# A change to a kernel

A Trainium2 kernel in Tile for eight cores. Each change is traced through the code before it is run; then its result is given, and at the end why.

## The inputs

From the reference program:

~~~python
kernel_name = 'mk_conv_preact_d1_conv_nhwc192_6e5b9d'
~~~

The reference program's inputs, by name, type and shape, before any split over the cores:

~~~text
x: bfloat16 [4, 256, 256, 192]
L0_conv_Wq: bfloat16 [192, 192]
L0_conv_bq: bfloat16 [192]
L0_conv_Wk: bfloat16 [192, 192]
L0_conv_bk: bfloat16 [192]
L0_conv_Wv: bfloat16 [192, 192]
L0_conv_bv: bfloat16 [192]
L0_conv_Wo: bfloat16 [192, 192]
L0_conv_bo: bfloat16 [192]
L0_conv_rel_table: bfloat16 [6, 15, 15]
~~~

## The kernel

This version passes the check below. Lines that stand in the diff are not repeated here, as marked.

~~~python
import ml_dtypes
import numpy as np
from concourse import bass, mybir
from concourse.kernels.custom_comms.operand import get_peer_info
from concourse.libnrt import PhysicalAddress, logical_to_physical_core_id
BF = mybir.dt.bfloat16
F32 = mybir.dt.float32
ET = mybir.EngineType
ACTF = mybir.ActivationFunctionType
# ... lines 10 to 17 stand in the diff
    return {}
def rank_pa(arm, r):
    return PhysicalAddress.from_phys(logical_to_physical_core_id(arm.logical - arm.logical % 8 + r))
def row_parts(i0, base, nxt):
    if i0 < 3:
        return [(base + 8 * i0 + 4, 0, 8)]
    return [(base + 28, 0, 4), (nxt, 64, 4)]
def host_consts():
# ... lines 26 to 32 stand in the diff
    vm = np.zeros((128, 96), np.float32)
    for h in range(3):
        vm[(p % 64) // 16 == h, h * 32:(h + 1) * 32] = 1
    c["vmask"] = vm
    c["gsel"] = (p96[:, None] // 6 == np.arange(16)[None]).astype(np.float32)
    c["gselT"] = np.ascontiguousarray(c["gsel"].T)
    t = np.arange(64)
    j, i = t // 8, t % 8
    kn = np.arange(16)
    j2, i2 = kn // 4, kn % 4
    mrow = ((i[:, None] < 4) != (i2[None] < 2)) * -1e30
    mcol = ((j[:, None] < 4) != (j2[None] < 2)) * -1e30
    mr = np.tile(mrow, (2, 6))
    mc = np.tile(mcol, (2, 6))
    mc[:64] = 0
    c["mcol"] = mc.astype(bf)
    tab = np.zeros((8, 128, 96), np.float32)
    tab[7] = mr
    c["mrow"] = tab.astype(bf)
    return c
def kernel(tc, ins, outs):
    nc = tc.nc
    out = outs[0]
    x = ins["x"]
    W = {n: ins["L0_conv_W" + n] for n in "qkvo"}
    B = {n: ins["L0_conv_b" + n] for n in "qkvo"}
    rel = ins["L0_conv_rel_table"]
    hc = {k: nc.inline_tensor(v, name="c_" + k) for k, v in host_consts().items()}
    pid = nc.partition_id()
    is0 = pid == 0
    with (
# ... lines 64 to 75 stand in the diff
        gselT = cp.tile([16, 96], F32, name="gselT")
        mcol = cp.tile([128, 96], BF, name="mcol")
# ... lines 78 to 84 stand in the diff
            t = xp.tile([128, 8, 192], BF, name="xg", tag="xg")
            xg[G] = t
            for r0, lo, n in row_parts(i0, pid * 32, ((pid + 1) % 8) * 32):
                xr = x[b, bass.ds(r0, n)]
                m = n * 16
                tf = t[:].rearrange("p j c -> p (j c)")
                if hf == 0:
                    eng.dma_start(out=tf[lo:lo + m], in_=xr[:, 4:132, :].rearrange("i (w j) c -> w i (j c)", j=8))
                else:
# ... lines 94 to 102 stand in the diff
        for k, n in enumerate("qkvo"):
            nc.scalar.dma_start(out=wraw[:, :, k, :], in_=W[n].rearrange("(c p) d -> p c d", p=96))
        braw = cp.tile([96, 3, 2], BF, name="braw")
        for k, n in enumerate("qkv"):
            nc.scalar.dma_start(out=braw[:, k, :], in_=B[n].rearrange("(c p) -> p c", p=96), allow_slow_non_contiguous=True)
        woA = cp.tile([97, 192], BF, name="woA")
        nc.scalar.dma_start(out=woA[96:97, :], in_=B["o"].rearrange("(o d) -> o d", o=1))
        nc.vector.tensor_copy(out=woA[0:96, :], in_=wraw[:, 0, 3, :])
        woB = wraw[:, 1, 3, :]
        ball = cp.tile([96, 3, 2], F32, name="ball")
        nc.vector.tensor_scalar(out=ball[:, 0, :], in0=braw[:, 0, :], scalar1=SCALE, scalar2=None, op0=ALU.mult)
        nc.vector.tensor_copy(out=ball[:, 1:3, :], in_=braw[:, 1:3, :])
        brev = cp.tile([64, 6, 16], BF, name="brev")
        for j in range(8):
            for kk in range(2):
                nc.scalar.dma_start(
                    out=brev[j * 8:(j + 1) * 8, :, kk * 8:(kk + 1) * 8],
                    in_=bass.AP(rel[:].tensor, rel[:].offset + (kk + 6) * 15 + j, [[15, 8], [225, 6], [1, 8]]),
                    allow_slow_non_contiguous=True)
        bias = cp.tile([64, 6, 16], BF, name="bias")
        for kn in range(16):
            j2, i2 = divmod(kn, 4)
            kr = 15 - (i2 * 4 + j2)
            nc.gpsimd.tensor_copy(out=bias[:, :, kn:kn + 1], in_=brev[:, :, kr:kr + 1])
        bps = sp.tile([128, 512], F32, name="bps", tag="sm")
        for w2 in range(2):
            nc.tensor.matmul(out=bps[64 * w2:64 * w2 + 64, 0:96], lhsT=ident[0:64, 0:64],
                             rhs=bias[:].rearrange("p h k -> p (h k)"), start=True, stop=True)
        bias2 = cp.tile([128, 96], BF, name="bias2")
        nc.vector.tensor_copy(out=bias2[:], in_=bps[:, 0:96])
        qT = [cp.tile([96, 2, 16, 64], BF, name=f"qT{i}") for i in range(2)]
# ... lines 134 to 140 stand in the diff
            nc.vector.memset(aT[i][96:97, 0], 1.0)
        osb = [cp.tile([128, 1536], BF, name=f"osb{i}") for i in range(2)]
# ... lines 143 to 217 stand in the diff
                                     start=(m == 0 and c == 0), stop=(m == 5 and c == 1), skip_group_check=True)
            bb = wp.tile([96, 6], F32, name="bb", tag="bb")
            nc.vector.tensor_reduce(out=bb[:], in_=pb[0:96, 0:12].rearrange("p (m u) -> p m u", u=2), axis=AX.X, op=ALU.add)
# ... lines 221 to 325 stand in the diff
            for arm in tc.SwitchCoreId([ET.Pool], n=128):
                r = arm.logical % 8
# ... lines 328 to 340 stand in the diff
                        cc.wait_inc(cred, 1, block_collective=True)
                    cc.remote_dma(L[:, r - 1], osb[G % 2][:], remote_sem=recv, pid=info.peer_pid,
                                  routing_id=info.peer_routing_id, dma_engine_mask=info.peer_dma_mask)
        def stores(G):
# ... lines 345 to 383 stand in the diff
~~~

## The check

Each version is built for the chip and then run in the instruction-level simulator with its race detector on. The run must end, and the outputs must be finite and agree with the reference within bounds. A version can fail by a data race, a semaphore race, a deadlock, NaN or inf, wrong values, a read of memory that it has not written, or a refusal by the build. The simulator fills memory that was never written with NaN and refuses most reads of bytes that still belong to an earlier tile. Tile gives a tile its slot at its first write; tiles of one tag take their slots in the order in which the code first writes them, while other ready work may be reordered; a deadlock over slots is found when the kernel is built.

## Change 1, to the kernel above

~~~diff
--- before.py
+++ after.py
@@ -10,8 +10,8 @@
 ALU = mybir.AluOpType
 AX = mybir.AxisListType
 NB = 3
-LA = 9
-XB = 10
+LA = 11
+XB = 14
 NG = 32
 SCALE = 32.0 ** -0.5
 def input_shard_spec():
@@ -26,7 +26,8 @@
     bf = ml_dtypes.bfloat16
     c = {}
     c["ident"] = np.eye(128).astype(bf)
-    c["ones"] = np.ones((128, 1)).astype(bf)
+    c["ones"] = np.ones((128, 32)).astype(bf)
+    c["sel4"] = (np.arange(128)[:, None] % 32 == 0).astype(np.float32)
     p96 = np.arange(96)
     c["kmask"] = (p96[:, None] // 32 == np.arange(3)[None]).astype(np.float32)
     p = np.arange(128)
@@ -64,12 +65,12 @@
         tc.sbuf_pool(name="const", bufs=1) as cp,
         tc.sbuf_pool(name="x", bufs=XB) as xp,
         tc.sbuf_pool(name="work", bufs=2) as wp,
-        tc.psum_pool(name="big", bufs=2) as bigp,
         tc.psum_pool(name="gram", bufs=1) as gp,
-        tc.psum_pool(name="small", bufs=3) as sp,
+        tc.psum_pool(name="ps", bufs=7) as sp,
     ):
         ident = cp.tile([128, 128], BF, name="ident")
-        ones = cp.tile([128, 1], BF, name="ones")
+        ones = cp.tile([128, 32], BF, name="ones")
+        sel4 = cp.tile([128, 1], F32, name="sel4")
         kmask = cp.tile([96, 3], F32, name="kmask")
         vmask = cp.tile([128, 96], F32, name="vmask")
         gsel = cp.tile([96, 16], F32, name="gsel")
@@ -78,7 +79,7 @@
         mrow = cp.tile([128, 96], BF, name="mrow")
         nc.scalar.dma_start(out=ident[:], in_=hc["ident"][:, :])
         nc.scalar.dma_start(out=ones[:], in_=hc["ones"][:, :])
-        xg, xT, xd = {}, {}, {}
+        xg = {}
         def load(G, eng):
             b, g = divmod(G, 8)
             i0, hf = divmod(g, 2)
@@ -94,9 +95,9 @@
                     eng.dma_start(out=tf[lo:lo + m - n], in_=xr[:, 132:252, :].rearrange("i (w j) c -> w i (j c)", j=8))
                     eng.dma_start(out=tf[lo + m - n:lo + m, 0:768], in_=xr[:, 252:256, :].rearrange("i j c -> i (j c)"))
                     eng.dma_start(out=tf[lo + m - n:lo + m, 768:1536], in_=xr[:, 0:4, :].rearrange("i j c -> i (j c)"))
-        for G in range(8):
-            load(G, nc.sync if G % 2 == 0 else nc.scalar)
-        for t, n in ((kmask, "kmask"), (vmask, "vmask"), (gsel, "gsel"), (gselT, "gselT"), (mcol, "mcol")):
+        for G in range(XB):
+            load(G, nc.sync if G % 2 == 0 or G >= 8 else nc.scalar)
+        for t, n in ((kmask, "kmask"), (vmask, "vmask"), (sel4, "sel4"), (gsel, "gsel"), (gselT, "gselT"), (mcol, "mcol")):
             nc.scalar.dma_start(out=t[:], in_=hc[n][:, :])
         nc.sync.dma_start(out=mrow[:], in_=hc["mrow"][bass.ds(pid, 1)].rearrange("o p f -> (o p) f"))
         wraw = cp.tile([96, 2, 4, 192], BF, name="wraw")
@@ -134,7 +135,6 @@
         Kbd = [cp.tile([96, 2, 3, 256], BF, name=f"Kbd{i}") for i in range(2)]
         Vbd = [cp.tile([128, 16, 96], BF, name=f"Vbd{i}") for i in range(2)]
         P = [cp.tile([128, 8, 2, 64], BF, name=f"P{i}") for i in range(2)]
-        PT = [cp.tile([128, 8, 128], BF, name=f"PT{i}") for i in range(2)]
         aT = [cp.tile([97, 2, 1024], BF, name=f"aT{i}") for i in range(2)]
         for i in range(2):
             nc.vector.memset(P[i][:, :, :, 48:64], 0.0)
@@ -143,75 +143,69 @@
         land = [cp.tile([128, 7, 1536], BF, name=f"land{i}") for i in range(NB)]
         smine = [cp.tile([16, 4], F32, name=f"smine{i}") for i in range(4)]
         sall = [cp.tile([16, 8, 4], F32, name=f"sall{i}") for i in range(4)]
-        gram = {}
-        Wf, bvec = {}, {}
-        def phase1(G):
+        gram, Wf, bvec, xT, xd = {}, {}, {}, {}, {}
+        def bank(name):
+            return sp.tile([128, 512], F32, name=name, tag="ps")
+        def bankh(name):
+            return sp.tile([128, 1024], BF, name=name, tag="ps")
+        def gramsum(G):
             b, g = divmod(G, 8)
             if g == 0:
-                gram[b] = gp.tile([128, 2, 97], F32, name="gram", tag="gram")
+                gram[b] = gp.tile([128, 512], F32, name="gram", tag="gram")
             gm = gram[b]
             t = xg[G]
-            xT[G] = xp.tile([96, 2, 1024], BF, name="xT", tag="xT")
-            xd[G] = xp.tile([96, 2, 16, 16], BF, name="xd", tag="xd")
-            for c in range(2):
-                tp = sp.tile([128, 1024], BF, name="tp", tag="sm")
-                for j in range(8):
+            for j in range(8):
+                for c in range(2):
                     xc = t[:, j, c * 96:(c + 1) * 96]
-                    nc.tensor.transpose(out=tp[0:96, j * 128:(j + 1) * 128], in_=xc, identity=ident[:])
-                    first = g == 0 and j == 0 and c == 0
-                    last = g == 7 and j == 7 and c == 1
-                    nc.tensor.matmul(out=gm[0:96, c, 0:96], lhsT=xc, rhs=xc, start=first, stop=False, skip_group_check=True)
-                    nc.tensor.matmul(out=gm[0:96, c, 96:97], lhsT=xc, rhs=ones[:], start=False, stop=last, skip_group_check=True)
-                nc.scalar.activation(out=xT[G][:, c, :], in_=tp[0:96, :], func=ACTF.Copy)
-            m1 = wp.tile([96, 8, 128], BF, name="m1", tag="m1")
-            v = xT[G][:].rearrange("p c (j u f) -> p (c j) u f", u=2, f=128)
-            nc.vector.tensor_tensor(out=m1[:], in0=v[:, :, 0, :], in1=v[:, :, 1, :], op=ALU.max)
-            ni = 4 if g >= 6 else 8
-            mv = m1[:].rearrange("p cj (h w i u) -> p (cj h) w i u", w=16, u=2, i=ni // 2)
-            na = 32 // ni
-            for c in range(2):
-                nc.vector.tensor_tensor(out=xd[G][:, c].rearrange("p w (a i) -> p a w i", a=na),
-                                        in0=mv[:, c * na:(c + 1) * na, :, :, 0], in1=mv[:, c * na:(c + 1) * na, :, :, 1], op=ALU.max)
+                    nc.tensor.matmul(out=gm[0:96, c * 96:(c + 1) * 96], lhsT=xc, rhs=xc,
+                                     start=(g == 0 and j == 0 and c == 0), stop=False, skip_group_check=True)
+            for j in range(8):
+                q = j % 4
+                nc.tensor.matmul(out=gm[q * 32:q * 32 + 32, 192:384], lhsT=ones[:], rhs=t[:, j, :],
+                                 start=(g == 0 and j == 3), stop=(g == 7 and j >= 4), skip_group_check=True)
         def stats_send(cc, b):
             gm = gram[b]
             st = wp.tile([96, 4], F32, name="st", tag="st")
-            junk = wp.tile([96, 96], F32, name="junk", tag="junk", bufs=1)
-            for c in range(2):
-                nc.vector.tensor_copy(out=st[:, 2 * c:2 * c + 1], in_=gm[0:96, c, 96:97])
-                nc.vector.tensor_tensor(out=junk[:], in0=gm[0:96, c, 0:96], in1=ident[0:96, 0:96], op=ALU.mult)
-                nc.vector.tensor_reduce(out=st[:, 2 * c + 1:2 * c + 2], in_=junk[:], axis=AX.X, op=ALU.add)
-            ps = sp.tile([128, 512], F32, name="ps", tag="sm")
-            nc.tensor.matmul(out=ps[0:16, 0:4], lhsT=gsel[:], rhs=st[:], start=True, stop=True)
-            nc.vector.tensor_copy(out=smine[b][:], in_=ps[0:16, 0:4])
+            junk = wp.tile([96, 192], F32, name="junk", tag="junk", bufs=1)
+            srow = wp.tile([128, 192], F32, name="srow", tag="srow", bufs=1)
+            nc.vector.tensor_copy(out=srow[:], in_=gm[:, 192:384])
+            nc.vector.tensor_tensor(out=junk[:].rearrange("p (c f) -> p c f", c=2), in0=gm[0:96, 0:192].rearrange("p (c f) -> p c f", c=2),
+                                    in1=ident[0:96, 0:96].unsqueeze(1).to_broadcast([96, 2, 96]), op=ALU.mult)
+            nc.vector.tensor_reduce(out=st[:, 0:2], in_=junk[:].rearrange("p (c f) -> p c f", c=2), axis=AX.X, op=ALU.add)
+            ps = bank("ps")
+            for c in range(2):
+                nc.tensor.matmul(out=ps[0:96, c:c + 1], lhsT=srow[:, c * 96:(c + 1) * 96], rhs=sel4[:],
+                                 start=(c == 0), stop=(c == 1), skip_group_check=True)
+            nc.vector.tensor_copy(out=st[:, 2:4], in_=ps[0:96, 0:2])
+            nc.tensor.matmul(out=ps[0:16, 4:8], lhsT=gsel[:], rhs=st[:], start=True, stop=True, skip_group_check=True)
+            nc.vector.tensor_copy(out=smine[b][:], in_=ps[0:16, 4:8])
             cc.remote_dma_broadcast_einops(sall[b][:], smine[b][:], remote_sem=cc.sems[2 * NB + 1 + b], repeat="R p f -> S p R f")
             cc.wait_inc(cc.sems[2 * NB + 1 + b], 16, acquire=[sall[b][:]])
+        half = cp.tile([16, 2], F32, name="half")
+        nc.vector.memset(half[:], -0.5)
         def stats_fold(b):
-            tot = wp.tile([16, 2, 2], F32, name="tot", tag="tot")
-            nc.vector.tensor_reduce(out=tot[:].rearrange("p c s -> p (c s)"), in_=sall[b][:].rearrange("p r f -> p f r"), axis=AX.X, op=ALU.add)
+            mv = wp.tile([16, 4], F32, name="mv", tag="mv")
+            nc.vector.tensor_reduce(out=mv[:], in_=sall[b][:].rearrange("p r f -> p f r"), axis=AX.X, op=ALU.add)
             n = 6.0 * 65536.0
-            mv = wp.tile([16, 2, 2], F32, name="mv", tag="mv")
-            nc.vector.tensor_scalar(out=mv[:], in0=tot[:], scalar1=1.0 / n, scalar2=None, op0=ALU.mult)
-            rm = wp.tile([16, 2, 2], F32, name="rm", tag="rm")
+            rm = wp.tile([16, 4], F32, name="rm", tag="rm")
             msq = wp.tile([16, 2], F32, name="msq", tag="msq")
-            nc.vector.tensor_tensor(out=msq[:], in0=mv[:, :, 0], in1=mv[:, :, 0], op=ALU.mult)
-            nc.vector.tensor_tensor(out=msq[:], in0=mv[:, :, 1], in1=msq[:], op=ALU.subtract)
+            nc.vector.tensor_scalar(out=rm[:, 2:4], in0=mv[:, 2:4], scalar1=-1.0 / n, scalar2=None, op0=ALU.mult)
+            nc.vector.tensor_tensor(out=msq[:], in0=rm[:, 2:4], in1=rm[:, 2:4], op=ALU.mult)
+            nc.vector.scalar_tensor_tensor(out=msq[:], in0=mv[:, 0:2], scalar=1.0 / n, in1=msq[:], op0=ALU.mult, op1=ALU.subtract)
             nc.vector.tensor_scalar(out=msq[:], in0=msq[:], scalar1=0.0, scalar2=1e-5, op0=ALU.max, op1=ALU.add)
-            half = wp.tile([16, 2], F32, name="half", tag="half")
-            nc.vector.memset(half[:], -0.5)
-            nc.gpsimd.tensor_tensor(out=rm[:, :, 0], in0=msq[:], in1=half[:], op=ALU.pow)
-            nc.vector.tensor_scalar(out=rm[:, :, 1], in0=mv[:, :, 0], scalar1=-1.0, scalar2=None, op0=ALU.mult)
-            ps = sp.tile([128, 512], F32, name="ps2", tag="sm")
-            nc.tensor.matmul(out=ps[0:96, 0:4], lhsT=gselT[:], rhs=rm[:].rearrange("p c s -> p (c s)"), start=True, stop=True)
-            ch = wp.tile([96, 2, 2], F32, name="ch", tag="ch")
-            nc.vector.tensor_copy(out=ch[:].rearrange("p c s -> p (c s)"), in_=ps[0:96, 0:4])
+            nc.gpsimd.tensor_tensor(out=rm[:, 0:2], in0=msq[:], in1=half[:], op=ALU.pow)
+            ps = bank("ps2")
+            nc.tensor.matmul(out=ps[0:96, 0:4], lhsT=gselT[:], rhs=rm[:], start=True, stop=True)
+            ch = wp.tile([96, 4], F32, name="ch", tag="ch")
+            nc.vector.tensor_copy(out=ch[:], in_=ps[0:96, 0:4])
             wf = wp.tile([96, 2, 576], BF, name="wf", tag="wf")
             for c in range(2):
-                nc.vector.tensor_scalar(out=wf[:, c, 0:192], in0=wraw[:, c, 0, :], scalar1=ch[:, c, 0:1], scalar2=SCALE, op0=ALU.mult, op1=ALU.mult)
-                nc.vector.tensor_scalar(out=wf[:, c, 192:576], in0=wraw[:, c, 1:3, :].rearrange("p k d -> p (k d)"), scalar1=ch[:, c, 0:1], scalar2=None, op0=ALU.mult)
+                nc.vector.tensor_scalar(out=wf[:, c, 0:192], in0=wraw[:, c, 0, :], scalar1=ch[:, c:c + 1], scalar2=SCALE, op0=ALU.mult, op1=ALU.mult)
+                nc.vector.tensor_scalar(out=wf[:, c, 192:576], in0=wraw[:, c, 1:3, :].rearrange("p k d -> p (k d)"), scalar1=ch[:, c:c + 1], scalar2=None, op0=ALU.mult)
             hl = wp.tile([96, 2, 2], BF, name="hl", tag="hl")
-            nc.vector.tensor_copy(out=hl[:, :, 0], in_=ch[:, :, 1])
-            nc.vector.tensor_tensor(out=hl[:, :, 1], in0=ch[:, :, 1], in1=hl[:, :, 0], op=ALU.subtract)
-            pb = sp.tile([128, 512], F32, name="pb", tag="sm")
+            nc.vector.tensor_copy(out=hl[:, :, 0], in_=ch[:, 2:4])
+            nc.vector.tensor_tensor(out=hl[:, :, 1], in0=ch[:, 2:4], in1=hl[:, :, 0], op=ALU.subtract)
+            pb = bank("pb")
             for m in range(6):
                 for c in range(2):
                     nc.tensor.matmul(out=pb[0:96, 2 * m:2 * m + 2], lhsT=wf[:, c, m * 96:(m + 1) * 96], rhs=hl[:, c, :],
@@ -221,105 +215,146 @@
             bv = wp.tile([96, 6], F32, name="bv", tag="bv")
             nc.vector.tensor_tensor(out=bv[:], in0=bb[:], in1=ball[:].rearrange("p k c -> p (k c)"), op=ALU.add)
             Wf[b], bvec[b] = wf, bv
-        def stageA(G):
-            b = G // 8
-            u = G % 2
+        def nrow(G):
+            return 4 if G % 8 >= 6 else 8
+        def t_half(G, c):
+            if c == 0:
+                xT[G] = wp.tile([96, 2, 1024], BF, name="xT", tag="xT")
+                xd[G] = wp.tile([96, 2, 16, 16], BF, name="xd", tag="xd", bufs=3)
+            tp = bankh("tp")
+            for j in range(8):
+                nc.tensor.transpose(out=tp[0:96, j * 128:(j + 1) * 128], in_=xg[G][:, j, c * 96:(c + 1) * 96], identity=ident[:])
+            nc.scalar.activation(out=xT[G][:, c, :], in_=tp[0:96, :], func=ACTF.Copy)
+            ni = nrow(G)
+            na = 32 // ni
+            m1 = wp.tile([96, 4, 128], BF, name="m1", tag="m1")
+            v = xT[G][:, c].rearrange("p (j u f) -> p j u f", u=2, f=128)
+            nc.vector.tensor_tensor(out=m1[:], in0=v[:, :, 0, :], in1=v[:, :, 1, :], op=ALU.max)
+            mv = m1[:].rearrange("p j (h w i u) -> p (j h) w i u", w=16, u=2, i=ni // 2)
+            nc.vector.tensor_tensor(out=xd[G][:, c].rearrange("p w (a i) -> p a w i", a=na),
+                                    in0=mv[:, :, :, :, 0], in1=mv[:, :, :, :, 1], op=ALU.max)
+        def q_half(G, c, h):
+            b, u, ni = G // 8, G % 2, nrow(G)
             wf, bv = Wf[b], bvec[b]
-            for c in range(2):
-                qp = bigp.tile([128, 1024], F32, name="qp", tag="big")
-                for h in range(2):
-                    for k in range(2):
-                        nc.tensor.matmul(out=qp[0:96, h * 512:(h + 1) * 512], lhsT=wf[:, k, c * 96:(c + 1) * 96],
-                                         rhs=xT[G][:, k, h * 512:(h + 1) * 512], start=(k == 0), stop=(k == 1))
-                ni = 4 if G % 8 >= 6 else 8
-                nc.scalar.activation(out=qT[u][:, c].rearrange("p w (a i) -> p a w i", i=ni),
-                                     in_=qp[0:96, :].rearrange("p (a w i) -> p a w i", w=16, i=ni),
-                                     func=ACTF.Identity, bias=bv[:, c:c + 1])
-            kp = sp.tile([128, 2, 256], F32, name="kp", tag="sm")
+            qp = bank("qp")
+            for k in range(2):
+                nc.tensor.matmul(out=qp[0:96, :], lhsT=wf[:, k, c * 96:(c + 1) * 96],
+                                 rhs=xT[G][:, k, h * 512:(h + 1) * 512], start=(k == 0), stop=(k == 1))
+            na = 32 // ni
+            nc.scalar.activation(out=qT[u][:, c].rearrange("p w (a i) -> p a w i", i=ni)[:, h * na:(h + 1) * na],
+                                 in_=qp[0:96, :].rearrange("p (a w i) -> p a w i", w=16, i=ni),
+                                 func=ACTF.Identity, bias=bv[:, c:c + 1])
+        def keys(G):
+            b, u = G // 8, G % 2
+            wf, bv = Wf[b], bvec[b]
+            kp = bank("kp")
             for c in range(2):
                 for k in range(2):
-                    nc.tensor.matmul(out=kp[0:96, c, :], lhsT=wf[:, k, 192 + c * 96:192 + (c + 1) * 96],
+                    nc.tensor.matmul(out=kp[0:96, c * 256:(c + 1) * 256], lhsT=wf[:, k, 192 + c * 96:192 + (c + 1) * 96],
                                      rhs=xd[G][:, k].rearrange("p w k -> p (w k)"), start=(c == 0 and k == 0),
                                      stop=(c == 1 and k == 1), skip_group_check=True)
-            for c in range(2):
-                nc.vector.scalar_tensor_tensor(
-                    out=Kbd[u][:, c], in0=kp[0:96, c, :].unsqueeze(1).to_broadcast([96, 3, 256]), scalar=bv[:, 2 + c:3 + c],
-                    in1=kmask[:].unsqueeze(2).to_broadcast([96, 3, 256]), op0=ALU.add, op1=ALU.mult)
-            x4 = wp.tile([96, 32, 4, 16], BF, name="x4", tag="x4", bufs=1)
-            nc.vector.tensor_copy(out=x4[:], in_=xd[G][:].rearrange("p c w k -> p (c w) k").unsqueeze(2).to_broadcast([96, 32, 4, 16]))
-            for w4 in range(4):
-                vp = sp.tile([128, 512], F32, name="vp", tag="sm")
-                for w in range(4):
+            kT = wp.tile([96, 2, 256], BF, name="kT", tag="kT")
+            for c in range(2):
+                nc.scalar.activation(out=kT[:, c, :], in_=kp[0:96, c * 256:(c + 1) * 256], func=ACTF.Identity, bias=bv[:, 2 + c:3 + c])
+            for c in range(2):
+                nc.gpsimd.tensor_tensor(out=Kbd[u][:, c], in0=kT[:, c].unsqueeze(1).to_broadcast([96, 3, 256]),
+                                        in1=kmask[:].unsqueeze(2).to_broadcast([96, 3, 256]), op=ALU.mult)
+        x4s = {}
+        def x4copy(G):
+            x4s[G] = wp.tile([96, 32, 4, 16], BF, name="x4", tag="x4", bufs=1)
+            nc.vector.tensor_copy(out=x4s[G][:], in_=xd[G][:].rearrange("p c w k -> p (c w) k").unsqueeze(2).to_broadcast([96, 32, 4, 16]))
+        def vals(G, w4):
+            b, u = G // 8, G % 2
+            wf = Wf[b]
+            vp = bank("vp")
+            for w in range(4):
+                for k in range(2):
                     for c in range(2):
-                        for k in range(2):
-                            nc.tensor.matmul(
-                                out=vp[64 * c:64 * c + 64, w * 96:(w + 1) * 96],
-                                lhsT=x4[:, k * 16 + w4 * 4 + w].rearrange("p h k -> p (h k)"),
-                                rhs=wf[:, k, 384 + c * 96:384 + (c + 1) * 96],
-                                start=(w == 0 and k == 0), stop=(w == 3 and k == 1), skip_group_check=True)
-                nc.vector.tensor_tensor(out=Vbd[u][:, w4 * 4:w4 * 4 + 4, :], in0=vp[:, 0:384].rearrange("p (w d) -> p w d", d=96),
-                                        in1=vmask[:].unsqueeze(1).to_broadcast([128, 4, 96]), op=ALU.mult)
-        def stageB(G):
-            b, g = divmod(G, 8)
-            i0, hf = divmod(g, 2)
+                        nc.tensor.matmul(
+                            out=vp[64 * c:64 * c + 64, w * 96:(w + 1) * 96],
+                            lhsT=x4s[G][:, k * 16 + w4 * 4 + w].rearrange("p h k -> p (h k)"),
+                            rhs=wf[:, k, 384 + c * 96:384 + (c + 1) * 96],
+                            start=(w == 0 and k == 0), stop=(w == 3 and k == 1), skip_group_check=True)
+            nc.vector.tensor_tensor(out=Vbd[u][:, w4 * 4:w4 * 4 + 4, :], in0=vp[:, 0:384].rearrange("p (w d) -> p w d", d=96),
+                                    in1=vmask[:].unsqueeze(1).to_broadcast([128, 4, 96]), op=ALU.mult)
+        Ss = {}
+        def scores(G, s):
+            g = G % 8
             u = G % 2
-            bv = bvec[b]
-            for s in range(2):
-                S = sp.tile([128, 512], F32, name="S", tag="sm")
+            S = Ss[G, s] = bank("S")
+            for w2 in range(2):
+                lo, hi = 64 * w2, 64 * w2 + 64
+                nc.tensor.matmul(out=S[lo:hi, 0:384], lhsT=ident[:, lo:hi], rhs=bias2[:].unsqueeze(1).to_broadcast([128, 4, 96]),
+                                 start=True, stop=False, skip_group_check=True)
+            if g >= 6:
                 for w2 in range(2):
                     lo, hi = 64 * w2, 64 * w2 + 64
-                    nc.tensor.matmul(out=S[lo:hi, 0:384], lhsT=ident[:, lo:hi], rhs=bias2[:].unsqueeze(1).to_broadcast([128, 4, 96]),
-                                     start=True, stop=False, skip_group_check=True)
-                    if i0 == 3:
-                        nc.tensor.matmul(out=S[lo:hi, 0:384], lhsT=ident[:, lo:hi], rhs=mrow[:].unsqueeze(1).to_broadcast([128, 4, 96]),
-                                         start=False, stop=False, skip_group_check=True)
-                    if hf == 1 and s == 1:
-                        nc.tensor.matmul(out=S[lo:hi, 288:384], lhsT=ident[:, lo:hi], rhs=mcol[:],
-                                         start=False, stop=False, skip_group_check=True)
-                    for a in range(4):
-                        w = (s * 4 + a) * 2 + w2
-                        for c in range(2):
-                            nc.tensor.matmul(out=S[lo:hi, a * 96 + c * 48:a * 96 + c * 48 + 48], lhsT=qT[u][:, c, w, :],
-                                             rhs=Kbd[u][:, c, :, w * 16:(w + 1) * 16], start=False, stop=(a == 3 and c == 1),
-                                             skip_group_check=True)
-                nm = wp.tile([128, 24], BF, name="nm", tag="nm")
-                nc.vector.tensor_reduce(out=nm[:], in_=S[:, 0:384].rearrange("p (h k) -> p h k", k=16), axis=AX.X, op=ALU.max, negate=True)
+                    nc.tensor.matmul(out=S[lo:hi, 0:384], lhsT=ident[:, lo:hi], rhs=mrow[:].unsqueeze(1).to_broadcast([128, 4, 96]),
+                                     start=False, stop=False, skip_group_check=True)
+            if g % 2 == 1 and s == 1:
                 for w2 in range(2):
                     lo, hi = 64 * w2, 64 * w2 + 64
-                    nc.tensor.matmul(out=S[lo:hi, 0:384], lhsT=ident[:, lo:hi], rhs=nm[:].unsqueeze(2).to_broadcast([128, 24, 16]),
-                                     start=False, stop=True, skip_group_check=True)
-                Pv = P[u][:, s * 4:(s + 1) * 4, :, 0:48]
-                nc.scalar.activation(out=Pv, in_=S[:, 0:384].rearrange("p (a c f) -> p a c f", a=4, c=2), func=ACTF.Exp)
-            Ph = P[u][:, :, :, 0:48].rearrange("p a c (h k) -> p (a c) h k", k=16)
-            sm = wp.tile([128, 16, 3], F32, name="smt", tag="smt")
+                    nc.tensor.matmul(out=S[lo:hi, 288:384], lhsT=ident[:, lo:hi], rhs=mcol[:],
+                                     start=False, stop=False, skip_group_check=True)
+            for a in range(4):
+                for c in range(2):
+                    for w2 in range(2):
+                        lo, hi = 64 * w2, 64 * w2 + 64
+                        w = (s * 4 + a) * 2 + w2
+                        nc.tensor.matmul(out=S[lo:hi, a * 96 + c * 48:a * 96 + c * 48 + 48], lhsT=qT[u][:, c, w, :],
+                                         rhs=Kbd[u][:, c, :, w * 16:(w + 1) * 16], start=False, stop=(a == 3 and c == 1),
+                                         skip_group_check=True)
+            nm = wp.tile([128, 24], BF, name="nm", tag="nm")
+            nc.vector.tensor_reduce(out=nm[:], in_=S[:, 0:384].rearrange("p (h k) -> p h k", k=16), axis=AX.X, op=ALU.max, negate=True)
+            Ss[G, s, 1] = nm
+        def expo(G, s):
+            u = G % 2
+            S, nm = Ss[G, s], Ss[G, s, 1]
+            for w2 in range(2):
+                lo, hi = 64 * w2, 64 * w2 + 64
+                nc.tensor.matmul(out=S[lo:hi, 0:384], lhsT=ident[:, lo:hi], rhs=nm[:].unsqueeze(2).to_broadcast([128, 24, 16]),
+                                 start=False, stop=True, skip_group_check=True)
+            nc.scalar.activation(out=P[u][:, s * 4:(s + 1) * 4, :, 0:48], in_=S[:, 0:384].rearrange("p (a c f) -> p a c f", a=4, c=2), func=ACTF.Exp)
+        def norm(G, s):
+            u = G % 2
+            Ph = P[u][:, s * 4:(s + 1) * 4, :, 0:48].rearrange("p a c (h k) -> p (a c) h k", k=16)
+            sm = wp.tile([128, 8, 3], F32, name="smt", tag="smt")
             nc.vector.tensor_reduce(out=sm[:], in_=Ph, axis=AX.X, op=ALU.add)
-            rs = wp.tile([128, 16, 3], F32, name="rs", tag="rs")
+            rs = wp.tile([128, 8, 3], F32, name="rs", tag="rs")
             nc.vector.reciprocal(out=rs[:], in_=sm[:])
-            nc.gpsimd.tensor_tensor(out=Ph, in0=Ph, in1=rs[:].unsqueeze(3).to_broadcast([128, 16, 3, 16]), op=ALU.mult)
-            tp = sp.tile([128, 1024], BF, name="ptp", tag="sm")
+            nc.gpsimd.tensor_tensor(out=Ph, in0=Ph, in1=rs[:].unsqueeze(3).to_broadcast([128, 8, 3, 16]), op=ALU.mult)
+        PT = {}
+        def ptrans(G):
+            u = G % 2
+            tp = bankh("ptp")
             for a in range(8):
                 nc.tensor.transpose(out=tp[:, a * 128:(a + 1) * 128], in_=P[u][:, a].rearrange("p c f -> p (c f)"), identity=ident[:])
-            nc.vector.tensor_copy(out=PT[u][:].rearrange("p a f -> p (a f)"), in_=tp[:])
-            ap = [bigp.tile([128, 1024], F32, name="ap", tag="big") for _ in range(2)]
-            for w in range(16):
+            PT[G] = wp.tile([128, 8, 128], BF, name="PT", tag="PT")
+            nc.vector.tensor_copy(out=PT[G][:].rearrange("p a f -> p (a f)"), in_=tp[:])
+        def pv(G, s):
+            b, u, ni = G // 8, G % 2, nrow(G)
+            bv = bvec[b]
+            ap = [bank("ap") for _ in range(2)]
+            for wl in range(8):
+                w = s * 8 + wl
                 a, w2 = divmod(w, 2)
                 for c in range(2):
-                    nc.tensor.matmul(out=ap[c][0:96, w * 64:(w + 1) * 64], lhsT=Vbd[u][64 * c:64 * c + 64, w, :],
-                                     rhs=PT[u][64 * c:64 * c + 64, a, 64 * w2:64 * w2 + 64], start=True, stop=True)
-            for c in range(2):
-                ni = 4 if g >= 6 else 8
-                nc.scalar.activation(out=aT[u][0:96, c].rearrange("p (a w i) -> p a w i", w=16, i=ni),
-                                     in_=ap[c][0:96, :].rearrange("p (w a i) -> p a w i", w=16, i=ni), func=ACTF.Identity, bias=bv[:, 4 + c:5 + c])
-            for jj in range(4):
-                fp = sp.tile([128, 512], F32, name="fp", tag="sm")
-                for q in range(2):
-                    j = jj * 2 + q
-                    nc.tensor.matmul(out=fp[:, q * 192:(q + 1) * 192], lhsT=aT[u][0:97, 0, j * 128:(j + 1) * 128], rhs=woA[:],
-                                     start=(q == 0), stop=False, skip_group_check=True)
-                    nc.tensor.matmul(out=fp[:, q * 192:(q + 1) * 192], lhsT=aT[u][0:96, 1, j * 128:(j + 1) * 128], rhs=woB,
-                                     start=False, stop=(q == 1), skip_group_check=True)
-                nc.vector.tensor_tensor(out=osb[u][:, jj * 384:(jj + 1) * 384], in0=fp[:, 0:384],
-                                        in1=xg[G][:, jj * 2:jj * 2 + 2, :].rearrange("p j c -> p (j c)"), op=ALU.add)
+                    nc.tensor.matmul(out=ap[c][0:96, wl * 64:(wl + 1) * 64], lhsT=Vbd[u][64 * c:64 * c + 64, w, :],
+                                     rhs=PT[G][64 * c:64 * c + 64, a, 64 * w2:64 * w2 + 64], start=True, stop=True)
+            for c in range(2):
+                nc.scalar.activation(out=aT[u][0:96, c].rearrange("p (a w i) -> p a w i", w=16, i=ni)[:, :, s * 8:(s + 1) * 8, :],
+                                     in_=ap[c][0:96, :].rearrange("p (w a i) -> p a w i", w=8, i=ni), func=ACTF.Identity, bias=bv[:, 4 + c:5 + c])
+        def proj(G, jj):
+            u = G % 2
+            fp = bank("fp")
+            for q in range(2):
+                j = jj * 2 + q
+                nc.tensor.matmul(out=fp[:, q * 192:(q + 1) * 192], lhsT=aT[u][0:97, 0, j * 128:(j + 1) * 128], rhs=woA[:],
+                                 start=(q == 0), stop=False, skip_group_check=True)
+                nc.tensor.matmul(out=fp[:, q * 192:(q + 1) * 192], lhsT=aT[u][0:96, 1, j * 128:(j + 1) * 128], rhs=woB,
+                                 start=False, stop=(q == 1), skip_group_check=True)
+            nc.vector.tensor_tensor(out=osb[u][:, jj * 384:(jj + 1) * 384], in0=fp[:, 0:384],
+                                    in1=xg[G][:, jj * 2:jj * 2 + 2, :].rearrange("p j c -> p (j c)"), op=ALU.add)
         def send(cc, G):
             L = land[G % NB]
             recv, cred, cdone = cc.sems[G % NB], cc.sems[NB + G % NB], cc.sems[2 * NB]
@@ -328,13 +363,17 @@
                 if r == 0:
                     cc.wait_entry_barrier(synchronizes=[])
                     if G >= NB:
+                        if G > NB:
+                            cc.wait_inc(cdone, 7, block_collective=True)
                         for rr in range(1, 8):
                             info = get_peer_info(arm.pa, rank_pa(arm, rr))
                             m = 1 << (info.peer_dma_mask.bit_length() - 1)
                             cc.remote_sem_update(cred, pid=info.peer_pid, routing_id=info.peer_routing_id,
-                                                 dma_engine_mask=m, release=[L[:]])
+                                                 dma_engine_mask=m, release=[L[:]], local_sem=cdone)
                     tot = sum(get_peer_info(rank_pa(arm, rr), arm.pa).peer_dma_mask.bit_count() for rr in range(1, 8))
                     cc.wait_inc(recv, tot, acquire=[L[:]])
+                    if G == NG - 1:
+                        cc.wait_inc(cdone, 7, block_collective=True)
                 else:
                     info = get_peer_info(arm.pa, rank_pa(arm, 0))
                     if G >= NB:
@@ -345,39 +384,74 @@
             b, g = divmod(G, 8)
             i0, hf = divmod(g, 2)
             L, S = land[G % NB], osb[G % 2]
-            parts = [(r, S[:]) if r == 0 else (r, L[:, r - 1]) for r in range(8)]
-            for r, src in parts:
-                for row, lo, n in row_parts(i0, r * 32, ((r + 1) % 8) * 32):
+            def put(row, lo, n, src, nr):
+                m = n * 16
+                kw = dict(cond=is0, cond_hint=False)
+                if nr > 1:
+                    o = out[b, row:row + (nr - 1) * 32 + n]
+                    many = lambda c0, c1: bass.AP(o.tensor, o.offset + c0 * 192,
+                                                  [[8 * 192, (c1 - c0) // 8], [256 * 192, n], [32 * 256 * 192, nr], [1, 1536]])
+                    tail = lambda c0: bass.AP(o.tensor, o.offset + c0 * 192, [[256 * 192, n], [32 * 256 * 192, nr], [1, 768]])
+                else:
                     o = out[b, row:row + n]
-                    m = n * 16
-                    kw = dict(cond=is0, cond_hint=False)
-                    if hf == 0:
-                        nc.sync.dma_start(out=o[:, 4:132, :].rearrange("i (w j) c -> w i (j c)", j=8), in_=src[lo:lo + m, :], **kw)
-                    else:
-                        nc.sync.dma_start(out=o[:, 132:252, :].rearrange("i (w j) c -> w i (j c)", j=8),
-                                          in_=src[lo:lo + m - n, :], **kw)
-                        nc.sync.dma_start(out=o[:, 252:256, :].rearrange("i j c -> i (j c)"), in_=src[lo + m - n:lo + m, 0:768], **kw)
-                        nc.sync.dma_start(out=o[:, 0:4, :].rearrange("i j c -> i (j c)"), in_=src[lo + m - n:lo + m, 768:1536], **kw)
+                    many = lambda c0, c1: bass.AP(o.tensor, o.offset + c0 * 192, [[8 * 192, (c1 - c0) // 8], [256 * 192, n], [1, 1536]])
+                    tail = lambda c0: bass.AP(o.tensor, o.offset + c0 * 192, [[256 * 192, n], [1, 768]])
+                f = (lambda a, z, c0, c1: src[a:z, :, c0:c1]) if nr > 1 else (lambda a, z, c0, c1: src[a:z, c0:c1])
+                if hf == 0:
+                    nc.sync.dma_start(out=many(4, 132), in_=f(lo, lo + m, 0, 1536), **kw)
+                else:
+                    nc.sync.dma_start(out=many(132, 252), in_=f(lo, lo + m - n, 0, 1536), **kw)
+                    nc.sync.dma_start(out=tail(252), in_=f(lo + m - n, lo + m, 0, 768), **kw)
+                    nc.sync.dma_start(out=tail(0), in_=f(lo + m - n, lo + m, 768, 1536), **kw)
+            for row, lo, n in row_parts(i0, 0, 32):
+                put(row, lo, n, S[:], 1)
+            for k, (row, lo, n) in enumerate(row_parts(i0, 32, 64)):
+                if k == 0:
+                    put(row, lo, n, L[:], 7)
+                else:
+                    put(row, lo, n, L[:, 0:6], 6)
+                    put(0, lo, n, L[:, 6], 1)
         with tc.collective(replica_groups=[list(range(8))], shared_outs=[t[:] for t in land] + [t[:] for t in sall],
                            sems=2 * NB + 1 + 4) as cc:
-            for G in range(LA):
-                if G + 1 >= 8 and G + 1 < NG:
-                    load(G + 1, nc.sync)
-                phase1(G)
-                if G == 7:
-                    stats_send(cc, 0)
-                    stats_fold(0)
-            stageA(0)
-            for s in range(NG):
-                if s + LA + 1 < NG:
-                    load(s + LA + 1, nc.sync)
-                if s + LA < NG:
-                    phase1(s + LA)
-                    if (s + LA) % 8 == 7:
-                        stats_send(cc, (s + LA) // 8)
-                        stats_fold((s + LA) // 8)
-                if s + 1 < NG:
-                    stageA(s + 1)
-                stageB(s)
-                send(cc, s)
-                stores(s)
+            def on(f, G, *a):
+                if 0 <= G < NG:
+                    f(G, *a)
+            for s in range(-LA, NG):
+                if s >= 1:
+                    on(load, s + XB - 1, nc.sync)
+                S1, S2, S3 = s + 1, s + 2, s + 3
+                if s + LA >= 8 and (s + LA) % 8 == 0 and s + LA < NG + 8:
+                    stats_fold((s + LA) // 8 - 1)
+                on(scores, S1, 0)
+                on(scores, S1, 1)
+                on(ptrans, s)
+                on(x4copy, S1)
+                on(gramsum, s + LA)
+                if (s + LA) % 8 == 7 and s + LA < NG:
+                    stats_send(cc, (s + LA) // 8)
+                on(expo, S1, 0)
+                on(expo, S1, 1)
+                on(t_half, S3, 0)
+                on(norm, S1, 0)
+                on(norm, S1, 1)
+                on(pv, s, 0)
+                on(q_half, S2, 0, 0)
+                on(q_half, S2, 0, 1)
+                on(pv, s, 1)
+                on(vals, S1, 0)
+                on(vals, S1, 1)
+                on(vals, S1, 2)
+                on(vals, S1, 3)
+                on(proj, s, 0)
+                on(proj, s, 1)
+                on(keys, S2)
+                on(q_half, S2, 1, 0)
+                on(q_half, S2, 1, 1)
+                on(proj, s, 2)
+                on(proj, s, 3)
+                on(t_half, S3, 1)
+                if s >= 0:
+                    send(cc, s)
+                    if s >= 1:
+                        stores(s - 1)
+            stores(NG - 1)
~~~

### Trace

**1. The diff in order.**
- Constants: `LA` 9→11, `XB` 10→14; `ones` becomes [128,32]; new `sel4` [128,1] fp32.
- Pools: PSUM `big` (2 tiles of 2 banks) and `small` (3) become `ps` with 7 slots; `gram` keeps 1.
- Loads: 14 up front, then `load(s + XB - 1)` per step. `xT`, `xd`, `PT` move to `wp`.
- `phase1` splits into `gramsum` and `t_half`; channel sums go through `gm[:, 192:384]`.
- `stats_send`/`stats_fold` reorder the statistics to (sq, sq, sum, sum).
- `stageA`/`stageB` split into `q_half`, `keys`, `x4copy`, `vals`, `scores`, `expo`, `norm`, `ptrans`, `pv`, `proj`. The `Kbd` mask moves to GpSimd.
- `send` gains `local_sem=cdone` and waits of 7.
- `stores` is deferred a step and uses hand-built patterns over several ranks.

**2. Space.** PSUM: `gram` is [128,512] fp32, 2 KiB, one bank. A `bank` is 2 KiB, and a `bankh` is 1024 bf16, also 2 KiB. 1 + 7 = 8 banks, exactly what exists. SBUF: pool `x` was 10×(3072+4096+1024) = 81920 bytes; now it is 14×3072 = 43008, plus 8192 for `xT` and 3072 for `xd`. It shrinks.

**3. Gram bank.** Do the two interleaved groups destroy each other's written-bits? At g=0, j=0, c=0 the start matmul writes partitions 0..95, so it clears quadrants 0–2 of the bank. c=1 has `start=False`, finds clear bits and overwrites. Then the sums: j=0,1,2 write quadrants 0,1,2 at columns 192..383, whose bits are still clear, so they overwrite. j=3 has `start=(g == 0 and j == 3)` at quadrant 3, which nothing has cleared; it clears only that quadrant. j=4..7 accumulate. At g=1..7 no start occurs. The next batch starts at s+LA=8(b+1), after `stats_send(b)` at 8b+7. The Trainium skill's PSUM page gives the clear as bank × written quadrants, so one start per region is what is needed. Output start 96 with M=32 is a column tile the TensorE page permits.

**4. `stats_send`.** `srow` copies all 128 partitions, each written in step 3. `sel4` is 1 at 0, 32, 64, 96, so `lhsT=srow[:, c*96:...]`, `rhs=sel4` adds the four partial sums: [96,1] per c. c=1 has no start and its column's bit is clear. The later `ps[0:16, 4:8]` start clears bits only, and depends through `st` on the copy out of columns 0:2. `st[:, 0:2]` holds the diagonal; all four columns are written before the `gsel` matmul. `sel4` is loaded in the constant loop. Each VectorE op here has at most one PSUM input.

**5. `stats_fold`.** `rm[:, 2:4]` = −sum/n, `msq` = mean², then `mv[:, 0:2]/n - msq`, clamp plus epsilon, power into `rm[:, 0:2]`. `ch[:, c]` is the rstd and `ch[:, 2:4]` the negative mean; `wf` uses `ch[:, c:c + 1]` and `hl` uses `ch[:, 2:4]`. The order agrees with step 4. `half` is memset once before the loop.

**6. Step timing.** Fold b runs at s=8b−3 (−3, 5, 13, 21); the bound `s + LA < NG + 8` admits 32 and not 40. First use of `Wf[b]` is `q_half` for G=8b at s=8b−2. For a group G:
- `gramsum` at G−11
- `t_half` at G−3
- `q_half`, `keys` at G−2
- `scores`, `x4copy`, `expo`, `norm`, `vals` at G−1
- `ptrans`, `pv`, `proj` at G

Every producer precedes its consumer.

**7. Reused buffers.** `xg`: at s=1 group 14 takes group 0's slot, whose last reader `proj(0, 3)` is in step 0; at s=18 group 31 takes 17's, likewise finished. `gramsum` at s=4 needs 15, loaded at s=2. `xT` (2): `t_half(s+3)` replaces xT[s+1], last read by `q_half` at s−1. `xd` (3): xd[s] was last read at s−1. `x4` (1): `vals` at s−1 precedes. `qT`, `Kbd`: written for s+2 after `scores(S1)`, which reads the other parity. `Vbd`, `P`: parity s+1 against s.

**8. Can the 7 `ps` slots lock up?** `scores` holds two S tiles until `expo`. Between them come only `ptp` and, every eighth step, the statistics' `ps`. Each frees itself through its own copy, so 4 live at most. `pv` holds two. No release waits on a later tile of the tag.

**9. Shapes.** `q_half`: ni=8 gives na=4, 4·16·8 = 512; ni=4 gives 8·16·4 = 512. `t_half`: m1 [96,4,128] becomes [4,16,4,2] or [8,16,2,2], matching a=4,i=4 or a=8,i=2. `pv` writes 8 windows × 64 = 512 columns and `w=8` matches. Its K=64 row tiles go to separate tiles `ap[0]`, `ap[1]`, hence different banks, as the row-tile rule requires. `vals` starts once per c, in disjoint quadrants. `keys` reads PSUM only by ScalarE; GpSimd sees `kT`, `kmask` and `Kbd`, all SBUF.

**10. `cdone`.** Does each wait meet its own increments? G=3 posts 7 updates without waiting; G=4..31 wait 7 and post 7; G=31 waits again. 29 batches, 29 waits, one batch outstanding. The one-engine mask `m` matches the peer's `wait_inc(cred, 1)`; +1 per local completion is consistent with it, though the Trainium skill does not say what `local_sem` adds.

**11. `land` credits.** `send(s)` for s≥3 releases land[s%3], whose reader `stores(s-3)` was issued in step s−2. `proj(s+1)` rewrites the osb that `stores(s-1)` read one step before. Peers get a credit after that release, and root's receive wait needs only their sends. No cycle appears. The lines that stand in the passing peer branch are unchanged.

**12. Stores.** i0<3: row 36+8·i0, seven ranks 32 rows apart, [w,i,r,f] = [16,8,7,1536] against L [128,7,1536]: the same order, p = w·8+i. i0=3, k=0: rows 60..., ending at 60+192+4 = 256. k=1: ranks 1..6 to rows 64..224, rank 7 (`L[:, 6]`) to row 0. This equals the old `((r+1)%8)*32`. Is a four-dimension DRAM pattern accepted? The old stores already paired [16,8,1536] with [128,1536], but four dimensions are new. The Trainium skill states no limit, so this remains a build risk, not a finding.

**13. Weighing.** No ordering, bank or value fault was met. The riskiest new accesses are the four-dimension store, whose element order step 12 confirms, and the shared gram bank, closed by `start=(g == 0 and j == 3)`. The forecast is a pass, with a build refusal over the store pattern as the main alternative.

Verdict before the run: it passes the check (chance of passing: 66 in 100).

### Result

The version was refused by the build.

~~~text
ValueError: Not enough space for pool "ps" with 28 kb per partition, max_allocated=0 in MemoryType.PSUM. There was 7 banks left
Pool allocated at kernel.py:83
~~~

## Trying a fix

The build asks for 28 kb per partition for pool "ps" and says that 7 banks are left, which is what `gram` leaves of eight. Seven slots of 2 KiB are only 14 kb, so the pool reserves two such sets. Slots belong to a tag. `bank` and `bankh` use `tag="ps"`, but the unchanged line for `bps` still says `tag="sm"`, and it takes its tile from the same `sp`. The two tags, with 7 slots of 2 KiB each, make 28 kb, or 14 banks. The change's line `tc.psum_pool(name="ps", bufs=7)` together with the new tag set this off; step 2 counted one tag only. A repair has to fit the pool into the 7 banks left. Retagging `bps` does that and keeps every slot; lowering `bufs` would give up slots. No other printed tile of `sp` carries the old tag.

~~~diff
--- before.py
+++ after.py
@@ -126,5 +126,5 @@
             kr = 15 - (i2 * 4 + j2)
             nc.gpsimd.tensor_copy(out=bias[:, :, kn:kn + 1], in_=brev[:, :, kr:kr + 1])
-        bps = sp.tile([128, 512], F32, name="bps", tag="sm")
+        bps = sp.tile([128, 512], F32, name="bps", tag="ps")
         for w2 in range(2):
             nc.tensor.matmul(out=bps[64 * w2:64 * w2 + 64, 0:96], lhsT=ident[0:64, 0:64],
~~~

With `bps` under `tag="ps"` the pool needs 7 × 2 KiB, and with `gram` that is exactly eight banks. `bps` is written before the main loop and its slot is free after the copy into `bias2`, so it adds no cycle over slots. The refusal came while space was assigned and may hide later faults: the count that `local_sem=cdone` adds, the four-dimension stores, or the order of the shared gram bank. A pass is somewhat more likely than not. Chance of passing: 66 in 100.

The patched version was refused by the build.

~~~text
ValueError: Unable to balance aps with more than 3 dims for APs out and land0_250 with shapes [16, 8, 7, 1536] and [128, 7, 1, 1536]; aps [[1536, 16], [49152, 8], [1572864, 7], [1, 1536]] and [[10752, 128], [1536, 7], [1, 1], [1, 1536]]
Generated at kernel.py:401
ant_traceback:   File "test.py", line 546, in test_kernel
_ret = kernel(tc, ins, outs)
File "kernel.py", line 456, in kernel
stores(s - 1)
File "kernel.py", line 410, in stores
put(row, lo, n, L[:], 7)
File "kernel.py", line 401, in put
nc.sync.dma_start(out=many(4, 132), in_=f(lo, lo + m, 0, 1536), **kw)
[cut]
~~~

### A second try, on top of the first

The run shows that the first fault is gone: the pools fit, and a refusal that it hid now appears. The message, whose traceback is cut, comes from `put(row, lo, n, L[:], 7)` with `hf == 0`. Its first pattern is `out`: `[[1536, 16], [49152, 8], [1572864, 7], [1, 1536]]`, the four dimensions that the changed `many` builds for w, i, rank and row data. The second is `land0_250`, 128 partitions by 7 ranks. Splitting 128 into 16 × 8 gives it four dimensions too, and more than three cannot be balanced. `many(132, 252)` has the same form with 15, and so does `nr` 6. A repair has to remove one dimension. Issuing `many` once per rank gives the three dimensions that the `S[:]` store already passed with; `tail`, with three, stays grouped.

~~~diff
--- before.py
+++ after.py
@@ -388,18 +388,20 @@
                 m = n * 16
                 kw = dict(cond=is0, cond_hint=False)
+                many = lambda c0, c1, r: bass.AP(o.tensor, o.offset + (r * 32 * 256 + c0) * 192,
+                                                 [[8 * 192, (c1 - c0) // 8], [256 * 192, n], [1, 1536]])
+                full = (lambda a, z, r: src[a:z, r, :]) if nr > 1 else (lambda a, z, r: src[a:z, :])
                 if nr > 1:
                     o = out[b, row:row + (nr - 1) * 32 + n]
-                    many = lambda c0, c1: bass.AP(o.tensor, o.offset + c0 * 192,
-                                                  [[8 * 192, (c1 - c0) // 8], [256 * 192, n], [32 * 256 * 192, nr], [1, 1536]])
                     tail = lambda c0: bass.AP(o.tensor, o.offset + c0 * 192, [[256 * 192, n], [32 * 256 * 192, nr], [1, 768]])
                 else:
                     o = out[b, row:row + n]
-                    many = lambda c0, c1: bass.AP(o.tensor, o.offset + c0 * 192, [[8 * 192, (c1 - c0) // 8], [256 * 192, n], [1, 1536]])
                     tail = lambda c0: bass.AP(o.tensor, o.offset + c0 * 192, [[256 * 192, n], [1, 768]])
                 f = (lambda a, z, c0, c1: src[a:z, :, c0:c1]) if nr > 1 else (lambda a, z, c0, c1: src[a:z, c0:c1])
                 if hf == 0:
-                    nc.sync.dma_start(out=many(4, 132), in_=f(lo, lo + m, 0, 1536), **kw)
+                    for r in range(nr):
+                        nc.sync.dma_start(out=many(4, 132, r), in_=full(lo, lo + m, r), **kw)
                 else:
-                    nc.sync.dma_start(out=many(132, 252), in_=f(lo, lo + m - n, 0, 1536), **kw)
+                    for r in range(nr):
+                        nc.sync.dma_start(out=many(132, 252, r), in_=full(lo, lo + m - n, r), **kw)
                     nc.sync.dma_start(out=tail(252), in_=f(lo + m - n, lo + m, 0, 768), **kw)
                     nc.sync.dma_start(out=tail(0), in_=f(lo + m - n, lo + m, 768, 1536), **kw)
~~~

Each full-row store is now [16, n, 1536] or [15, n, 1536] against 16n or 15n partitions of one rank, the form already accepted for `S[:]`. The step of `r * 32 * 256 * 192` elements is the removed rank step 1572864, so every row keeps its place. `tail` pairs [n, nr, 768] with the same shape on both sides. What remains are faults that the refusals hid, above all the counts on `cdone` and values from the shared gram bank. Chance of passing: 64 in 100.

The patched version passed the check.

The run confirms both repairs together for the check; the patched version was not run on a chip. The patch cures both faults. It gives up the grouping over ranks for the full-row stores, which go out once per rank as before the change; `tail` stays grouped. No run tested the parts of the second patch singly.

## Why change 1 failed

Tiles of one tag share the pool's `bufs` slots unless their `tile` calls set their own `bufs`, and every further tag gets its own set; the refused total bears this out. Before the change one tag served all printed tiles of `sp`, so the pool held a single set.

The second rule is the builder's, stated in its own message: a DMA whose two patterns still need more than three dimensions once matched is refused. The earlier stores looped over the ranks, and so no transfer had more than three.

On a chip. The build refuses this version, so no program exists and nothing reaches a chip.

The trace in hindsight. Step 2 failed: "1 + 7 = 8 banks, exactly what exists." It took `bufs=7` as the size of the pool without listing the `sp.tile` calls. The unchanged setup line of `bps` was printed in the kernel, and `bank` and `bankh` in the diff.

Step 8 counted only live `ps` tiles; that answers whether this tag can lock up, not how many tags the pool holds. Step 13's "No ordering, bank or value fault was met" rests on step 2 and is false as to banks.

Step 12 put the right question, "Is a four-dimension DRAM pattern accepted?", and left it as "a build risk, not a finding". The second refusal answers it with no. The element order that step 12 confirms, and that step 13 leans on, does not bear on that: a pattern can name the right elements and still have too many dimensions. `tail`, with three, was grouped over the ranks as well and needed no repair.

Recounted, the SBUF sums of step 2 and the 29 waits against 29 batches of step 10 hold.

To carry over. When a change merges PSUM pools or renames a tag, list every remaining `tile` call on that pool, including unchanged setup lines, and sum `bufs` × banks over its tags. When a change groups several DMAs into one, count the dimensions left on both sides after matching: here more than three were refused, though the element order was right.
